# A change to a kernel

A Trainium2 kernel in raw Bass. Each change is traced through the code before it is run; then its result is given, and at the end why.

## The inputs

From the reference program:

~~~python
kernel_name = 'mk_cond_resid_d2_seqx_r8_dc9c1e'
~~~

The reference program's inputs, by name, type and shape:

~~~text
x: float32 [32, 128, 128]
cond_1024: float32 [32, 128]
L0_cond_Wxz: float32 [128, 128]
L0_cond_bxz: float32 [128]
L0_cond_Whz: float32 [128, 128]
L0_cond_bhz: float32 [128]
L0_cond_Wxr: float32 [128, 128]
L0_cond_bxr: float32 [128]
L0_cond_Whr: float32 [128, 128]
L0_cond_bhr: float32 [128]
L0_cond_Wxh: float32 [128, 128]
L0_cond_bxh: float32 [128]
L0_cond_Whh: float32 [128, 128]
L0_cond_bhh: float32 [128]
L0_cond_Whq: float32 [128, 128]
L0_cond_bhq: float32 [128]
L1_cond_router_w: float32 [8, 128]
L1_cond_router_t_w: float32 [8, 128]
L1_cond_router_bias: float32 [8]
L1_cond_sw1: float32 [256, 128]
L1_cond_sw3: float32 [256, 128]
L1_cond_sw2: float32 [128, 256]
L1_cond_rw1: float32 [8, 64, 128]
L1_cond_rw2: float32 [8, 128, 64]
~~~

## The kernel

This version passes the check below.

~~~python
from contextlib import ExitStack
import concourse.bass as bass
from concourse import mybir
F32 = mybir.dt.float32
BF16 = mybir.dt.bfloat16
F16 = mybir.dt.float16
U32 = mybir.dt.uint32
ALU = mybir.AluOpType
ACT = mybir.ActivationFunctionType
AX_X = mybir.AxisListType.X
P = 128
B, T, C, E = 32, 128, 128, 8
GS = 8
GT = GS * B
GROUPS = T // GS
TILES = GT // P
PAIR_BANK = (0, 1, 2, 2)
SHARED = 2
PAIRS = 4
WARM_UP = 44
PROJECT = ((5, 0), (6, 1), (7, 1))
READ_OUT, ROUTER, TURN_GATES = (0, 0), (1, 1), (7, 2)
SHARED_HIDDEN = ((2, 1), (2, 2), (3, 1), (3, 2))
ROUTED_HIDDEN = ((0, 1), (2, 0), (4, 0), (5, 1))
OUT_SHARED = ((1, 0), (4, 1))
OUT_ROUTED = ((3, 0), (5, 2), (6, 0), (7, 0))
A_SLOTS = (READ_OUT, ROUTER) + SHARED_HIDDEN
IDLE_PRODUCTS = (3, 4)
EPS = 1e-9
EULER = 2.718281828459045
W_Q = 0
W_SW1 = W_Q + C
W_SW3 = W_SW1 + SHARED * P
W_RW1 = W_SW3 + SHARED * P
W_SW2 = W_RW1 + PAIRS * P
W_RW2 = W_SW2 + SHARED * C
W_ROUTER = W_RW2 + PAIRS * C
W_ROUTER_T = W_ROUTER + E
W_END = W_ROUTER_T + E
S_COND = 0
S_BHQ = S_COND + P
S_RBIAS = S_BHQ + 1
S_IOTA = S_RBIAS + TILES * E
S_BIAS_IN = S_IOTA + TILES * E
S_BIAS_REC = S_BIAS_IN + 3
S_END = S_BIAS_REC + 3
R_KEPT, R_UPD, H_RESET, Z_STATE, RW_END = (P * i for i in range(5))
def gru_moe_program(nc: bass.Bass, x_t, w_in, w_rec, w_moe, small, selectors, identity, gate_of_rows, out_t):
    with ExitStack() as ctx:
        def sb(name, shape, dtype=F32):
            return ctx.enter_context(nc.sbuf_tensor(name, shape, dtype))
        def sem(name):
            return ctx.enter_context(nc.semaphore(name))
        def bank(name):
            return ctx.enter_context(nc.psum_tensor(name, [P, 512], F32))
        x_ring = sb("x_ring", [P, 2, GT])
        w_in_sb = sb("w_in_sb", [P, 3 * P])
        w_rec_sb = sb("w_rec_sb", [P, 3 * P])
        w_scaled = sb("w_scaled", [P, RW_END])
        z_rest = sb("z_rest", [P, P])
        z_split = sb("z_split", [P, 3, P], BF16)
        moe_w = sb("moe_w", [P, W_END])
        small_sb = sb("small_sb", [P, S_END])
        sel_sb = sb("sel_sb", [3 * E, PAIRS, P], BF16)
        ident = sb("ident", [P, P], BF16)
        bias_sum = sb("bias_sum", [P, 3])
        bias_rest = sb("bias_rest", [P, 3])
        bias_part = sb("bias_part", [P, 3, 3], BF16)
        bias_t = sb("bias_t", [9, P], BF16)
        gate_rows = sb("gate_rows", [9, 3, GT], BF16)
        zeros = sb("zeros", [P, GT], BF16)
        table_out = sb("table_out", [P, 1])
        tanh_r = sb("tanh_r", [P, B])
        tanh_z = sb("tanh_z", [P, B])
        cand = sb("cand", [P, B])
        reset = sb("reset", [P, B])
        kept = sb("kept", [P, B])
        upd = sb("upd", [P, B])
        state_high = sb("state_high", [P, B], F16)
        state_low = sb("state_low", [P, B], F16)
        g_hist = sb("g_hist", [P, 2, GT])
        x1 = sb("x1", [P, 2, GT])
        silu_tanh = sb("silu_tanh", [P, SHARED, GT])
        silu_a = sb("silu_a", [P, SHARED, GT])
        hid_s = sb("hid_s", [P, 2, SHARED, GT])
        gelu = sb("gelu", [P, PAIRS, GT])
        hid_r = sb("hid_r", [P, PAIRS, GT])
        out_sb = sb("out_sb", [P, 2, GT])
        t_bias = sb("t_bias", [P, TILES, E])
        euler = sb("euler", [P, TILES, E])
        unit = sb("unit", [P, TILES, E])
        epsilon = sb("epsilon", [P, TILES])
        neg_logit = sb("neg_logit", [P, TILES, E])
        exp_neg = sb("exp_neg", [P, TILES, E])
        one_plus = sb("one_plus", [P, TILES, E])
        score = sb("score", [P, TILES, E])
        sel_score = sb("sel_score", [P, TILES, E])
        top8 = sb("top8", [P, TILES, 8])
        top8_at = sb("top8_at", [P, TILES, 8], U32)
        first = sb("first", [P, TILES, E])
        second = sb("second", [P, TILES, E])
        mask = sb("mask", [P, TILES, E])
        chosen = sb("chosen", [P, TILES, E])
        denom = sb("denom", [P, TILES])
        denom_eps = sb("denom_eps", [P, TILES])
        inverse = sb("inverse", [P, TILES])
        gate_scale = sb("gate_scale", [P, TILES])
        even_gate = sb("even_gate", [P, TILES])
        by_score = sb("by_score", [P, TILES, E])
        by_half = sb("by_half", [P, TILES, E])
        combine = sb("combine", [P, TILES, E])
        comb_rest = sb("comb_rest", [P, TILES, E])
        comb_parts = sb("comb_parts", [P, TILES, 3, E], BF16)
        comb_t = sb("comb_t", [3 * E, GT], BF16)
        bank_r, bank_z, bank_h = bank("bank_r"), bank("bank_z"), bank("bank_h")
        work = [bank("work0"), bank("work1"), bank("work2")]
        bank_o = bank("bank_o")
        bank_m = bank("bank_m")
        y_ps = bank_m[:, 0:GT]
        score_ps = bank_m[:, GT:GT + TILES * E]
        bias_ps = bank_m[0:9, 384:384 + P // 2].bitcast(BF16)
        comb_ps = bank_o[0:3 * E, GT:GT + GT // 2].bitcast(BF16)
        late_comb_ps = bank_m[0:3 * E, 384:384 + GT // 2].bitcast(BF16)
        small_loaded, w_in_loaded, w_rec_loaded, moe_loaded = sem("small_loaded"), sem("w_in_loaded"), sem("w_rec_loaded"), sem("moe_loaded")
        x_loaded, out_free = [sem("x_loaded0"), sem("x_loaded1")], [sem("out_free0"), sem("out_free1")]
        setup_step, zeroed, bias_split, bias_turned, bias_ready = sem("setup_step"), sem("zeroed"), sem("bias_split"), sem("bias_turned"), sem("bias_ready")
        w_reset_ready, w_gates_ready, w_z_ready = sem("w_reset_ready"), sem("w_gates_ready"), sem("w_z_ready")
        g_init, tb_ps_done, table_ready, moe_scaled = sem("g_init"), sem("tb_ps_done"), sem("table_ready"), sem("moe_scaled")
        r_pre, z_pre, h_pre = sem("r_pre"), sem("z_pre"), sem("h_pre")
        r_ready, z_ready, cand_ready = sem("r_ready"), sem("z_ready"), sem("cand_ready")
        reset_ready, kept_ready, upd_ready = sem("reset_ready"), sem("kept_ready"), sem("upd_ready")
        state_split = sem("state_split")
        half_zeroed = sem("half_zeroed")
        g_done = sem("g_done")
        y_done, scores_done, comb_t_done = sem("y_done"), sem("scores_done"), sem("comb_t_done")
        silu_pre, gelu_pre, out_done = sem("silu_pre"), sem("gelu_pre"), sem("out_done")
        silu_tanh_done, gelu_done, comb_copied = sem("silu_tanh_done"), sem("gelu_done"), sem("comb_copied")
        x1_done, silu_a_done, hid_s_done, hid_r_done = sem("x1_done"), sem("silu_a_done"), sem("hid_s_done"), sem("hid_r_done")
        final_done, late_gates_done = sem("final_done"), sem("late_gates_done")
        neg_done, score_done, top_done, top_at_done = sem("neg_done"), sem("score_done"), sem("top_done"), sem("top_at_done")
        picked_done, denom_done, inverse_done, scale_done = sem("picked_done"), sem("denom_done"), sem("inverse_done"), sem("scale_done")
        exp_done, one_plus_done, sel_done = sem("exp_done"), sem("one_plus_done"), sem("sel_done")
        constants_set, mask_done, denom_eps_done = sem("constants_set"), sem("mask_done"), sem("denom_eps_done")
        gated_done, combine_done, comb_rest_done, parts_done = sem("gated_done"), sem("combine_done"), sem("comb_rest_done"), sem("parts_done")
        def over_groups(eng, group):
            group(0, 0, 0)
            group(1, 1, 1)
            with eng.Fori(1, GROUPS // 2 - 1) as pair:
                group(pair * 2, 0, None)
                group(pair * 2 + 1, 1, None)
            group(GROUPS - 2, 0, GROUPS - 2)
            group(GROUPS - 1, 1, GROUPS - 1)
        def has_next(at):
            return at is None or at < GROUPS - 1
        def has_a(at):
            return at is None or at >= 1
        def has_b(at):
            return at is None or at >= 2
        def late_hidden(pair):
            return (bank_r, bank_z)[pair // 2][:, pair % 2 * GT:(pair % 2 + 1) * GT]
        def late_gate(pair):
            return (work[0], work[1], work[2], bank_h)[pair][:, 0:GT]
        block = ctx.enter_context(nc.Block())
        @block.sync
        def _(sp):
            for half in out_free:
                sp.sem_inc(half, 16)
            sp.dma_start(x_ring[:, 0, :], x_t[:, 0:GT]).then_inc(x_loaded[0], 16)
            sp.dma_start(w_in_sb[:, :], w_in).then_inc(w_in_loaded, 16)
            sp.dma_start(x_ring[:, 1, :], x_t[:, GT:2 * GT]).then_inc(x_loaded[1], 16)
            sp.dma_start(moe_w[:, :], w_moe).then_inc(moe_loaded, 16)
            sp.dma_start(sel_sb[:, :, :], selectors).then_inc(moe_loaded, 16)
            def store(k, parity):
                sp.wait_ge(final_done, k - 1)
                sp.dma_start(out_t[:, bass.ds((k - 2) * GT, GT)], out_sb[:, parity, :]).then_inc(out_free[parity], 16)
            def group(k, parity, at):
                if has_a(at) and has_next(at):
                    sp.wait_ge(x1_done, k)
                    sp.dma_start(x_ring[:, 1 - parity, :],
                                 x_t[:, bass.ds((k + 1) * GT, GT)]).then_inc(x_loaded[1 - parity], 16)
                if has_b(at):
                    store(k, parity)
            over_groups(sp, group)
            store(GROUPS, 0)
            store(GROUPS + 1, 1)
            for half in out_free:
                sp.wait_ge(half, 16 + 16 * GROUPS // 2)
        @block.tensor
        def _(pe):
            def recur(dst, col, weights, data):
                return pe.matmul(dst[:, col:col + B], w_scaled[:, weights:weights + P], data[:, :],
                                 start=False, stop=True, skip_group_check=True)
            def recur_z(col, data, part):
                for m in range(3 - part):
                    last = pe.matmul(bank_z[:, col:col + B], z_split[:, m, :], data[:, :],
                                     start=False, stop=True, skip_group_check=True)
                return last
            def project(dst, gate, parity, start=False):
                half = dst[:, parity * GT:(parity + 1) * GT]
                pe.matmul(half, w_in_sb[:, gate * P:(gate + 1) * P], x_ring[:, parity, :],
                          start=start, stop=True, skip_group_check=True)
                pe.matmul(half, bias_t[:, :], gate_rows[:, gate, :],
                          start=False, stop=True, skip_group_check=True)
            def keep_warm(n):
                for _ in range(n):
                    pe.matmul(bank_o[:, 0:GT], zeros[:, 0:P], zeros[:, :], start=True, stop=True)
            def weights(col, width=P):
                return moe_w[:, col:col + width]
            def read_out(k, a):
                pe.wait_ge(g_done, k * GS)
                pe.matmul(y_ps, weights(W_Q), g_hist[:, a, :], start=True, stop=True).then_inc(y_done, 1)
            def router(k, a, tile):
                if tile == 0:
                    pe.wait_ge(x1_done, k)
                mm = pe.matmul(score_ps[:, tile * E:(tile + 1) * E], x1[:, a, tile * P:(tile + 1) * P],
                               weights(W_ROUTER, E), start=True, stop=True)
                if tile == TILES - 1:
                    mm.then_inc(scores_done, 1)
            def shared_hidden(k, a, chunk, with_b, half):
                dst = work[chunk]
                if half == 0:
                    if with_b:
                        pe.wait_ge(hid_r_done, (k - 2) * PAIRS + chunk + 1)
                    pe.matmul(dst[:, 0:GT], weights(W_SW1 + chunk * P), x1[:, a, :], start=True, stop=True)
                else:
                    pe.matmul(dst[:, GT:2 * GT], weights(W_SW3 + chunk * P), x1[:, a, :],
                              start=True, stop=True).then_inc(silu_pre, 1)
            def routed_hidden(k, b, pair):
                if pair == 0:
                    pe.wait_ge(comb_copied, k - 1)
                    pe.wait_ge(hid_s_done, (k - 2) * SHARED + 1)
                elif pair == 1:
                    pe.wait_ge(hid_s_done, (k - 1) * SHARED)
                elif pair == 3:
                    pe.wait_ge(hid_r_done, (k - 2) * PAIRS + 3)
                dst = work[PAIR_BANK[pair]]
                pe.matmul(dst[:, GT:2 * GT], sel_sb[:, pair, :], comb_t[:, :], start=True, stop=True)
                pe.matmul(dst[:, 0:GT], weights(W_RW1 + pair * P), x1[:, b, :],
                          start=True, stop=True).then_inc(gelu_pre, 1)
            def out_shared(k, b, chunk):
                pe.matmul(bank_o[:, 0:GT], weights(W_SW2 + chunk * C), hid_s[:, b, chunk, :],
                          start=(chunk == 0), stop=False)
            def out_routed(k, pair):
                pe.wait_ge(hid_r_done, (k - 2) * PAIRS + pair + 1)
                mm = pe.matmul(bank_o[:, 0:GT], weights(W_RW2 + pair * C), hid_r[:, pair, :],
                               start=False, stop=(pair == PAIRS - 1))
                if pair == PAIRS - 1:
                    mm.then_inc(out_done, 1)
            def turn_gates(k, dst):
                pe.wait_ge(parts_done, k)
                for tile in range(TILES):
                    mm = pe.transpose(dst[:, tile * P:(tile + 1) * P],
                                      comb_parts[:, tile, :, :].rearrange("p m e -> p (m e)"), ident[:, :])
                mm.then_inc(comb_t_done, 1)
            pe.wait_ge(zeroed, 1)
            keep_warm(WARM_UP)
            pe.wait_ge(bias_split, 1)
            pe.transpose(bias_ps, bias_part[:, :, :].rearrange("p m g -> p (m g)"), ident[:, :]).then_inc(bias_turned, 1)
            pe.wait_ge(x_loaded[0], 16)
            pe.wait_ge(w_in_loaded, 16)
            pe.wait_ge(w_rec_loaded, 16)
            pe.wait_ge(bias_ready, 1)
            cond = small_sb[:, S_COND:S_COND + B]
            project(bank_r, 0, 0, start=True)
            pe.matmul(bank_r[:, 0:B], w_rec_sb[:, 0:P], cond,
                      start=False, stop=True, skip_group_check=True).then_inc(r_pre, 1)
            project(bank_z, 1, 0, start=True)
            pe.matmul(bank_z[:, 0:B], w_rec_sb[:, P:2 * P], cond,
                      start=False, stop=True, skip_group_check=True).then_inc(z_pre, 1)
            project(bank_h, 2, 0, start=True)
            pe.wait_ge(w_reset_ready, 1)
            def group(k, parity, at):
                a, b = 1 - parity, parity
                def fill(slot):
                    if has_next(at):
                        if slot == PROJECT[0]:
                            pe.wait_ge(x_loaded[1 - parity], x_count(k, parity))
                        if slot in PROJECT:
                            gate = PROJECT.index(slot)
                            if has_a(at):
                                pe.wait_ge(half_zeroed, (k - 1) * 3 + gate + 1)
                            project((bank_r, bank_z, bank_h)[gate], gate, 1 - parity)
                    if has_a(at):
                        if slot == READ_OUT:
                            read_out(k, a)
                        if slot == ROUTER:
                            router(k, a, 0)
                            router(k, a, 1)
                        if slot in SHARED_HIDDEN:
                            n = SHARED_HIDDEN.index(slot)
                            shared_hidden(k, a, n // 2, has_b(at), n % 2)
                    if has_b(at):
                        if slot in OUT_SHARED:
                            out_shared(k, b, OUT_SHARED.index(slot))
                        if slot in OUT_ROUTED:
                            out_routed(k, OUT_ROUTED.index(slot))
                        if slot in ROUTED_HIDDEN:
                            routed_hidden(k, b, ROUTED_HIDDEN.index(slot))
                    elif at is not None and slot[1] < 2 and not (has_a(at) and slot in A_SLOTS):
                        keep_warm(IDLE_PRODUCTS[slot[1]])
                    if has_a(at) and slot == TURN_GATES:
                        if has_b(at):
                            pe.wait_ge(final_done, k - 1)
                        turn_gates(k, comb_ps)
                for s in range(GS):
                    here = parity * GT + s * B
                    nxt = here + B if s < GS - 1 else (1 - parity) * GT
                    pe.wait_ge(reset_ready, k * GS + s + 1)
                    recur(bank_h, here, H_RESET, reset).then_inc(h_pre, 1)
                    if at == 0 and s == 0:
                        pe.wait_ge(w_gates_ready, 1)
                    if at == 0 and s == GS // 2:
                        pe.wait_ge(moe_scaled, 1)
                        pe.matmul(score_ps[:, 0:E], small_sb[:, S_COND:S_COND + P], weights(W_ROUTER_T, E),
                                  start=True, stop=True).then_inc(tb_ps_done, 1)
                    fill((s, 0))
                    if has_next(at) or s < GS - 1:
                        pe.wait_ge(kept_ready, k * GS + s + 1)
                        recur(bank_r, nxt, R_KEPT, kept)
                        pe.wait_ge(upd_ready, k * GS + s + 1)
                        recur(bank_r, nxt, R_UPD, upd).then_inc(r_pre, 1)
                    fill((s, 1))
                    if has_next(at) or s < GS - 1:
                        if at == 0 and s == 0:
                            pe.wait_ge(w_z_ready, 1)
                        if has_a(at) and has_next(at) and s == 5:
                            pe.wait_ge(half_zeroed, (k - 1) * 3 + 2)
                        for part, data in enumerate((state_high, state_low)):
                            pe.wait_ge(state_split, (k * GS + s) * 2 + part + 1)
                            mm = recur_z(nxt, data, part)
                        mm.then_inc(z_pre, 1)
                    fill((s, 2))
            def x_count(k, parity):
                return (k + 1 - (1 - parity)) * 8 + 16
            over_groups(pe, group)
            k, a, b = GROUPS, 1, 0
            read_out(k, a)
            routed_hidden(k, b, 0)
            pe.wait_ge(final_done, k - 2)
            out_shared(k, b, 0)
            router(k, a, 0)
            router(k, a, 1)
            routed_hidden(k, b, 1)
            routed_hidden(k, b, 2)
            out_shared(k, b, 1)
            for chunk in range(SHARED):
                shared_hidden(k, a, chunk, True, 0)
                shared_hidden(k, a, chunk, True, 1)
            out_routed(k, 0)
            out_routed(k, 1)
            routed_hidden(k, b, 3)
            out_routed(k, 2)
            out_routed(k, 3)
            for pair in range(PAIRS):
                mm = pe.matmul(late_hidden(pair), weights(W_RW1 + pair * P), x1[:, a, :], start=True, stop=True)
                if pair % 2:
                    mm.then_inc(gelu_pre, 2)
            pe.wait_ge(final_done, k - 1)
            pe.wait_ge(hid_s_done, k * SHARED)
            out_shared(k + 1, a, 0)
            out_shared(k + 1, a, 1)
            turn_gates(k, late_comb_ps)
            pe.wait_ge(comb_copied, k)
            for pair in range(PAIRS):
                pe.matmul(late_gate(pair), sel_sb[:, pair, :], comb_t[:, :], start=True, stop=True).then_inc(late_gates_done, 1)
            for pair in range(PAIRS):
                out_routed(k + 1, pair)
        @block.scalar
        def _(act):
            act.dma_start(small_sb[:, :], small).then_inc(small_loaded, 16)
            act.dma_start(ident[:, :], identity).then_inc(small_loaded, 16)
            act.dma_start(w_rec_sb[:, :], w_rec).then_inc(w_rec_loaded, 16)
            act.dma_start(gate_rows[:, :, :], gate_of_rows).then_inc(small_loaded, 16)
            act.wait_ge(zeroed, 1)
            act.activation(table_out[:, :], zeros[:, 0:1], ACT.Gelu).then_inc(table_ready, 1)
            def silu_gate(k, chunk):
                act.wait_ge(silu_pre, (k - 1) * SHARED + chunk + 1)
                act.activation(silu_tanh[:, chunk, :], work[chunk][:, 0:GT], ACT.Tanh, scale=0.5).then_inc(silu_tanh_done, 1)
            def gelu_of(k, pair, src):
                act.wait_ge(gelu_pre, (k - 2) * PAIRS + pair + 1)
                act.activation(gelu[:, pair, :], src, ACT.Gelu).then_inc(gelu_done, 1)
            def keep_gates(k, src):
                act.wait_ge(comb_t_done, k - 1)
                act.activation(comb_t[:, :], src, ACT.Copy).then_inc(comb_copied, 1)
            def zero_half(dst, parity):
                act.activation(dst[:, parity * GT:(parity + 1) * GT], zeros[:, :], ACT.Copy).then_inc(half_zeroed, 1)
            def group(k, parity, at):
                for s in range(GS):
                    col = parity * GT + s * B
                    act.wait_ge(r_pre, k * GS + s + 1)
                    act.activation(tanh_r[:, :], bank_r[:, col:col + B], ACT.Tanh, scale=0.5).then_inc(r_ready, 1)
                    if has_a(at) and has_next(at) and s == 4:
                        zero_half(bank_r, 1 - parity)
                    act.wait_ge(z_pre, k * GS + s + 1)
                    act.activation(tanh_z[:, :], bank_z[:, col:col + B], ACT.Tanh, scale=0.5).then_inc(z_ready, 1)
                    act.wait_ge(h_pre, k * GS + s + 1)
                    act.activation(cand[:, :], bank_h[:, col:col + B], ACT.Tanh).then_inc(cand_ready, 1)
                    if has_b(at) and s == 0:
                        keep_gates(k, comb_ps)
                    if has_a(at) and has_next(at) and s in (5, 7):
                        zero_half(bank_z if s == 5 else bank_h, 1 - parity)
                    if has_a(at) and s in (3, 4):
                        silu_gate(k, s - 3)
                    if has_b(at) and s in (1, 2, 4, 6):
                        pair = (1, 2, 4, 6).index(s)
                        gelu_of(k, pair, work[PAIR_BANK[pair]][:, 0:GT])
            over_groups(act, group)
            k = GROUPS
            keep_gates(k, comb_ps)
            for pair in range(3):
                gelu_of(k, pair, work[PAIR_BANK[pair]][:, 0:GT])
            for chunk in range(SHARED):
                silu_gate(k, chunk)
            gelu_of(k, 3, work[PAIR_BANK[3]][:, 0:GT])
            for pair in range(PAIRS):
                gelu_of(k + 1, pair, late_hidden(pair))
            keep_gates(k + 1, late_comb_ps)
        @block.vector
        def _(dve):
            done = [0]
            def then(ins):
                done[0] += 1
                ins.then_inc(setup_step, 1)
                dve.wait_ge(setup_step, done[0])
            dve.memset(zeros[:, :], 0.0).then_inc(zeroed, 1)
            dve.wait_ge(small_loaded, 48)
            then(dve.tensor_tensor(bias_sum[:, :], small_sb[:, S_BIAS_IN:S_BIAS_REC], small_sb[:, S_BIAS_REC:S_END], ALU.add))
            then(dve.tensor_copy(bias_part[:, 0, :], bias_sum[:, :]))
            then(dve.tensor_tensor(bias_rest[:, :], bias_sum[:, :], bias_part[:, 0, :], ALU.subtract))
            then(dve.tensor_copy(bias_part[:, 1, :], bias_rest[:, :]))
            dve.tensor_tensor(bias_part[:, 2, :], bias_rest[:, :], bias_part[:, 1, :], ALU.subtract).then_inc(bias_split, 1)
            dve.tensor_scalar(g_hist[:, 1, GT - B:GT], small_sb[:, S_COND:S_COND + B], 2.0, None, ALU.mult).then_inc(g_init, 1)
            dve.wait_ge(bias_turned, 1)
            dve.tensor_copy(bias_t[:, :], bias_ps).then_inc(bias_ready, 1)
            def scale_weights(dst, gate, factor):
                return dve.tensor_scalar(w_scaled[:, dst:dst + P], w_rec_sb[:, gate * P:(gate + 1) * P], factor, None, ALU.mult)
            dve.wait_ge(w_rec_loaded, 16)
            scale_weights(H_RESET, 2, 0.25).then_inc(w_reset_ready, 1)
            scale_weights(R_KEPT, 0, 0.25)
            scale_weights(R_UPD, 0, -0.5).then_inc(w_gates_ready, 1)
            def z_setup():
                whole = w_scaled[:, Z_STATE:Z_STATE + P]
                then(scale_weights(Z_STATE, 1, 0.5))
                then(dve.tensor_copy(z_split[:, 0, :], whole))
                then(dve.tensor_tensor(z_rest[:, :], whole, z_split[:, 0, :], ALU.subtract))
                then(dve.tensor_copy(z_split[:, 1, :], z_rest[:, :]))
                dve.tensor_tensor(z_split[:, 2, :], z_rest[:, :], z_split[:, 1, :], ALU.subtract).then_inc(w_z_ready, 1)
            def experts_setup():
                dve.wait_ge(moe_loaded, 32)
                then(dve.tensor_scalar(moe_w[:, W_Q:W_Q + C], moe_w[:, W_Q:W_Q + C], 0.5, None, ALU.mult))
                dve.tensor_scalar(moe_w[:, W_SW2:W_RW2], moe_w[:, W_SW2:W_RW2], 0.5, None, ALU.mult).then_inc(moe_scaled, 1)
            def keep_cond_scores():
                dve.wait_ge(tb_ps_done, 1)
                for tile in range(TILES):
                    ins = dve.tensor_copy(t_bias[:, tile, :], score_ps[:, 0:E])
                then(ins)
            def residual(k, a):
                dve.wait_ge(y_done, k)
                dve.scalar_tensor_tensor(out=x1[:, a, :], in0=y_ps, scalar=small_sb[:, S_BHQ:S_BHQ + 1],
                                         in1=x_ring[:, a, :], op0=ALU.add, op1=ALU.add).then_inc(x1_done, 1)
            def negate_logits(k):
                dve.wait_ge(scores_done, k)
                dve.scalar_tensor_tensor(out=neg_logit[:, :, :], in0=score_ps.rearrange("p (t e) -> p t e", e=E), scalar=-1.0,
                                         in1=t_bias[:, :, :], op0=ALU.mult, op1=ALU.subtract).then_inc(neg_done, 1)
            def sigmoid_scores(k):
                dve.wait_ge(one_plus_done, k)
                dve.reciprocal(score[:, :, :], one_plus[:, :, :]).then_inc(score_done, 1)
            def sort_scores():
                for tile in range(TILES):
                    ins = dve.max(top8[:, tile, :], sel_score[:, tile, :])
                ins.then_inc(top_done, 1)
            def sorted_experts():
                for tile in range(TILES):
                    ins = dve.max_index(top8_at[:, tile, :], top8[:, tile, :], sel_score[:, tile, :])
                ins.then_inc(top_at_done, 1)
            def pick_two(k):
                dve.wait_ge(top_at_done, k)
                iota = small_sb[:, S_IOTA:S_BIAS_IN].rearrange("p (t e) -> p t e", e=E)
                for n, pick in enumerate((first, second)):
                    ins = dve.tensor_tensor(pick[:, :, :], iota, top8_at[:, :, n:n + 1].broadcast_to([P, TILES, E]), ALU.is_equal)
                ins.then_inc(picked_done, 1)
            def sum_chosen(k):
                dve.wait_ge(mask_done, k)
                for tile in range(TILES):
                    ins = dve.tensor_tensor_reduce(chosen[:, tile, :], mask[:, tile, :], score[:, tile, :], 1.0, 0.0,
                                                   ALU.mult, ALU.add, denom[:, tile:tile + 1])
                ins.then_inc(denom_done, 1)
            def invert_sum(k):
                dve.wait_ge(denom_eps_done, k)
                dve.reciprocal(inverse[:, :], denom_eps[:, :]).then_inc(inverse_done, 1)
                dve.tensor_scalar(even_gate[:, :], denom[:, :], EPS, 0.5, ALU.is_le, ALU.mult)
            def scale_gates(k):
                dve.wait_ge(inverse_done, k)
                dve.scalar_tensor_tensor(out=gate_scale[:, :], in0=denom[:, :], scalar=EPS,
                                         in1=inverse[:, :], op0=ALU.is_gt, op1=ALU.mult).then_inc(scale_done, 1)
            def silu_first(k, chunk):
                dve.wait_ge(silu_tanh_done, (k - 1) * SHARED + chunk + 1)
                dve.scalar_tensor_tensor(out=silu_a[:, chunk, :], in0=silu_tanh[:, chunk, :], scalar=1.0,
                                         in1=work[chunk][:, 0:GT], op0=ALU.add, op1=ALU.mult).then_inc(silu_a_done, 1)
            def silu_second(k, a, chunk):
                dve.wait_ge(silu_a_done, (k - 1) * SHARED + chunk + 1)
                dve.tensor_tensor(hid_s[:, a, chunk, :], silu_a[:, chunk, :],
                                  work[chunk][:, GT:2 * GT], ALU.mult).then_inc(hid_s_done, 1)
            def gate_hidden(k, pair, gate):
                dve.wait_ge(gelu_done, (k - 2) * PAIRS + pair + 1)
                dve.tensor_tensor(hid_r[:, pair, :], gelu[:, pair, :], gate, ALU.mult).then_inc(hid_r_done, 1)
            def finish(k, b):
                dve.wait_ge(out_done, k - 1)
                dve.wait_ge(out_free[b], (k - b) * 8)
                dve.scalar_tensor_tensor(out=out_sb[:, b, :], in0=bank_o[:, 0:GT], scalar=1.0 / 3.0,
                                         in1=x1[:, b, :], op0=ALU.mult, op1=ALU.add).then_inc(final_done, 1)
            def group(k, parity, at):
                a, b = 1 - parity, parity
                def fill(slot):
                    if has_b(at) and slot == (0, 0):
                        silu_second(k - 1, b, 1)
                    if has_a(at):
                        if slot == (1, 0):
                            residual(k, a)
                        if slot == (2, 0):
                            negate_logits(k)
                        if slot == (4, 0):
                            silu_first(k, 0)
                            sigmoid_scores(k)
                            dve.wait_ge(sel_done, k)
                        if slot == (4, 1):
                            sort_scores()
                            dve.wait_ge(top_done, k)
                        if slot == (4, 2):
                            sorted_experts()
                        if slot == (5, 2):
                            pick_two(k)
                        if slot == (6, 0):
                            silu_first(k, 1)
                        if slot == (6, 1):
                            sum_chosen(k)
                        if slot == (6, 2):
                            invert_sum(k)
                        if slot == (7, 0):
                            scale_gates(k)
                            silu_second(k, a, 0)
                    pair = {(2, 0): 0, (3, 0): 1, (5, 0): 2, (6, 2): 3}.get(slot)
                    if has_b(at) and pair is not None:
                        gate_hidden(k, pair, work[PAIR_BANK[pair]][:, GT:2 * GT])
                    if has_b(at) and slot == (7, 2):
                        finish(k, b)
                for s in range(GS):
                    t = k * GS + s
                    before = g_hist[:, parity, (s - 1) * B:s * B] if s else g_hist[:, 1 - parity, GT - B:GT]
                    if at == 0 and s == 0:
                        dve.wait_ge(g_init, 1)
                    else:
                        dve.wait_ge(g_done, t)
                    dve.wait_ge(r_ready, t + 1)
                    dve.scalar_tensor_tensor(out=reset[:, :], in0=tanh_r[:, :], scalar=1.0, in1=before,
                                             op0=ALU.add, op1=ALU.mult).then_inc(reset_ready, 1)
                    fill((s, 0))
                    dve.wait_ge(z_ready, t + 1)
                    dve.scalar_tensor_tensor(out=kept[:, :], in0=tanh_z[:, :], scalar=1.0, in1=before,
                                             op0=ALU.add, op1=ALU.mult).then_inc(kept_ready, 1)
                    fill((s, 1))
                    dve.wait_ge(cand_ready, t + 1)
                    dve.scalar_tensor_tensor(out=upd[:, :], in0=tanh_z[:, :], scalar=1.0, in1=cand[:, :],
                                             op0=ALU.subtract, op1=ALU.mult).then_inc(upd_ready, 1)
                    state = g_hist[:, parity, s * B:(s + 1) * B]
                    dve.wait_ge(upd_ready, t + 1)
                    dve.scalar_tensor_tensor(out=state, in0=kept[:, :], scalar=0.5,
                                             in1=upd[:, :], op0=ALU.mult, op1=ALU.subtract).then_inc(g_done, 1)
                    dve.scalar_tensor_tensor(out=state_high[:, :], in0=kept[:, :], scalar=0.5,
                                             in1=upd[:, :], op0=ALU.mult, op1=ALU.subtract).then_inc(state_split, 1)
                    dve.wait_ge(state_split, t * 2 + 1)
                    dve.tensor_tensor(state_low[:, :], state, state_high[:, :], ALU.subtract).then_inc(state_split, 1)
                    if at == 0 and s == 0:
                        z_setup()
                    if at == 0 and s == GS // 4:
                        experts_setup()
                    if at == 0 and s == GS - 2:
                        keep_cond_scores()
                    fill((s, 2))
            over_groups(dve, group)
            k, a, b = GROUPS, 1, 0
            dve.wait_ge(final_done, k - 2)
            residual(k, a)
            silu_second(k - 1, b, 1)
            gate_hidden(k, 0, work[PAIR_BANK[0]][:, GT:2 * GT])
            negate_logits(k)
            for pair in (1, 2):
                gate_hidden(k, pair, work[PAIR_BANK[pair]][:, GT:2 * GT])
            for chunk in range(SHARED):
                silu_first(k, chunk)
            for chunk in range(SHARED):
                silu_second(k, a, chunk)
            gate_hidden(k, 3, work[PAIR_BANK[3]][:, GT:2 * GT])
            finish(k, b)
            sigmoid_scores(k)
            dve.wait_ge(sel_done, k)
            sort_scores()
            dve.wait_ge(top_done, k)
            sorted_experts()
            pick_two(k)
            sum_chosen(k)
            invert_sum(k)
            scale_gates(k)
            for pair in range(PAIRS):
                dve.wait_ge(late_gates_done, pair + 1)
                gate_hidden(k + 1, pair, late_gate(pair))
            finish(k + 1, a)
        @block.gpsimd
        def _(pool):
            pool.memset(euler[:, :, :], EULER)
            pool.memset(unit[:, :, :], 1.0)
            pool.memset(epsilon[:, :], EPS).then_inc(constants_set, 1)
            pool.wait_ge(constants_set, 1)
            def group(k, parity, at):
                if not has_a(at):
                    return
                route(k)
            def route(k):
                pool.wait_ge(neg_done, k)
                pool.tensor_tensor(exp_neg[:, :, :], euler[:, :, :], neg_logit[:, :, :], ALU.pow).then_inc(exp_done, 1)
                pool.wait_ge(exp_done, k)
                pool.tensor_tensor(one_plus[:, :, :], exp_neg[:, :, :], unit[:, :, :], ALU.add).then_inc(one_plus_done, 1)
                pool.wait_ge(score_done, k)
                rbias = small_sb[:, S_RBIAS:S_IOTA].rearrange("p (t e) -> p t e", e=E)
                pool.tensor_tensor(sel_score[:, :, :], score[:, :, :], rbias, ALU.add).then_inc(sel_done, 1)
                pool.wait_ge(picked_done, k)
                pool.tensor_tensor(mask[:, :, :], first[:, :, :], second[:, :, :], ALU.add).then_inc(mask_done, 1)
                pool.wait_ge(denom_done, k)
                pool.tensor_tensor(denom_eps[:, :], denom[:, :], epsilon[:, :], ALU.add).then_inc(denom_eps_done, 1)
                pool.wait_ge(scale_done, k)
                for out, data, scale in ((by_score, chosen, gate_scale), (by_half, mask, even_gate)):
                    pool.tensor_tensor(out[:, :, :], data[:, :, :],
                                       scale[:, :].rearrange("p (t e) -> p t e", e=1).broadcast_to([P, TILES, E]),
                                       ALU.mult).then_inc(gated_done, 1)
                pool.wait_ge(gated_done, k * 2)
                pool.tensor_tensor(combine[:, :, :], by_score[:, :, :], by_half[:, :, :], ALU.add).then_inc(combine_done, 1)
                pool.wait_ge(combine_done, k)
                def top(t):
                    return t[:, :, :].bitcast(BF16)[:, :, 1::2]
                pool.tensor_tensor(comb_rest[:, :, :], combine[:, :, :], top(combine), ALU.subtract).then_inc(comb_rest_done, 1)
                pool.tensor_copy(comb_parts[:, :, 0, :], top(combine))
                pool.wait_ge(comb_rest_done, k)
                pool.tensor_tensor(comb_parts[:, :, 2, :], comb_rest[:, :, :], top(comb_rest), ALU.subtract)
                pool.tensor_copy(comb_parts[:, :, 1, :], top(comb_rest)).then_inc(parts_done, 1)
            over_groups(pool, group)
            route(GROUPS)
def kernel(x, cond_1024, L0_cond_Wxz, L0_cond_bxz, L0_cond_Whz, L0_cond_bhz, L0_cond_Wxr, L0_cond_bxr, L0_cond_Whr,
           L0_cond_bhr, L0_cond_Wxh, L0_cond_bxh, L0_cond_Whh, L0_cond_bhh, L0_cond_Whq, L0_cond_bhq,
           L1_cond_router_w, L1_cond_router_t_w, L1_cond_router_bias, L1_cond_sw1, L1_cond_sw3, L1_cond_sw2,
           L1_cond_rw1, L1_cond_rw2):
    import ml_dtypes
    import numpy as np
    import concourse.bacc as _bacc
    from concourse.bass_utils import run_bass_kernel_spmd as _run
    def arr(a):
        return np.asarray(a)
    def side_by_side(*parts):
        return np.ascontiguousarray(np.concatenate(parts, axis=1))
    rw1 = arr(L1_cond_rw1).reshape(E * 64, C).T
    sw2 = arr(L1_cond_sw2).T.reshape(SHARED, P, C).transpose(1, 0, 2).reshape(P, SHARED * C)
    rw2 = arr(L1_cond_rw2).transpose(0, 2, 1).reshape(PAIRS, P, C).transpose(1, 0, 2).reshape(P, PAIRS * C)
    iota = np.tile(np.arange(E, dtype=np.float32), (P, TILES))
    chunk_of = np.arange(P) // 64
    select = np.zeros((3, E, PAIRS, P), ml_dtypes.bfloat16)
    for pair in range(PAIRS):
        for e in range(2):
            select[:, 2 * pair + e, pair, chunk_of == e] = 1
    arrays = {
        "x_t": np.ascontiguousarray(arr(x).transpose(2, 1, 0).reshape(C, T * B)),
        "w_in": side_by_side(arr(L0_cond_Wxr).T, arr(L0_cond_Wxz).T, arr(L0_cond_Wxh).T),
        "w_rec": side_by_side(arr(L0_cond_Whr).T, arr(L0_cond_Whz).T, arr(L0_cond_Whh).T),
        "w_moe": side_by_side(arr(L0_cond_Whq).T, arr(L1_cond_sw1).T, arr(L1_cond_sw3).T, rw1, sw2, rw2,
                              arr(L1_cond_router_w).T, arr(L1_cond_router_t_w).T),
        "small": side_by_side(np.tile(arr(cond_1024).T, (1, P // B)), arr(L0_cond_bhq)[:, None],
                              np.tile(arr(L1_cond_router_bias), (P, TILES)), iota,
                              np.stack([arr(L0_cond_bxr), arr(L0_cond_bxz), arr(L0_cond_bxh)], axis=1),
                              np.stack([arr(L0_cond_bhr), arr(L0_cond_bhz), arr(L0_cond_bhh)], axis=1)),
        "selectors": select.reshape(3 * E, PAIRS, P),
        "identity": np.eye(P, dtype=ml_dtypes.bfloat16),
        "gate_of_rows": np.repeat(np.tile(np.eye(3, dtype=ml_dtypes.bfloat16), (3, 1))[:, :, None], GT, axis=2),
    }
    nc = _bacc.Bacc("TRN2", target_bir_lowering=False, num_devices=1)
    args = [nc.dram_tensor(name, a.shape, mybir.dt.from_np(a.dtype), kind="ExternalInput").ap()
            for name, a in arrays.items()]
    out_t = nc.dram_tensor("out_t", (C, T * B), F32, kind="ExternalOutput").ap()
    gru_moe_program(nc, *args, out_t)
    result = _run(nc, [arrays], core_ids=[0])
    return np.ascontiguousarray(np.asarray(result.results[0]["out_t"]).reshape(C, T, B).transpose(2, 1, 0))
~~~

## The check

Each version is built for the chip and then run in the instruction-level simulator with its race detector on. The run must end, and the outputs must be finite and agree with the reference within bounds. A version can fail by a data race, a semaphore race, a deadlock, NaN or inf, wrong values, a read of memory that it has not written, or a refusal by the build. The simulator fills memory that was never written with NaN and refuses most reads of bytes that still belong to an earlier tile.

## Change 1, to the kernel above

~~~diff
--- before.py
+++ after.py
@@ -17,14 +17,14 @@
 PAIR_BANK = (0, 1, 2, 2)
 SHARED = 2
 PAIRS = 4
-WARM_UP = 44
+WARM_UP = (28, 5)
 PROJECT = ((5, 0), (6, 1), (7, 1))
 READ_OUT, ROUTER, TURN_GATES = (0, 0), (1, 1), (7, 2)
 SHARED_HIDDEN = ((2, 1), (2, 2), (3, 1), (3, 2))
 ROUTED_HIDDEN = ((0, 1), (2, 0), (4, 0), (5, 1))
 OUT_SHARED = ((1, 0), (4, 1))
 OUT_ROUTED = ((3, 0), (5, 2), (6, 0), (7, 0))
-A_SLOTS = (READ_OUT, ROUTER) + SHARED_HIDDEN
+A_SLOTS = (READ_OUT,) + SHARED_HIDDEN
 IDLE_PRODUCTS = (3, 4)
 EPS = 1e-9
 EULER = 2.718281828459045
@@ -44,7 +44,7 @@
 S_BIAS_IN = S_IOTA + TILES * E
 S_BIAS_REC = S_BIAS_IN + 3
 S_END = S_BIAS_REC + 3
-R_KEPT, R_UPD, H_RESET, Z_STATE, RW_END = (P * i for i in range(5))
+R_KEPT, R_UPD, H_RESET, RW_END = (P * i for i in range(4))
 def gru_moe_program(nc: bass.Bass, x_t, w_in, w_rec, w_moe, small, selectors, identity, gate_of_rows, out_t):
     with ExitStack() as ctx:
         def sb(name, shape, dtype=F32):
@@ -57,6 +57,7 @@
         w_in_sb = sb("w_in_sb", [P, 3 * P])
         w_rec_sb = sb("w_rec_sb", [P, 3 * P])
         w_scaled = sb("w_scaled", [P, RW_END])
+        z_whole = sb("z_whole", [P, P])
         z_rest = sb("z_rest", [P, P])
         z_split = sb("z_split", [P, 3, P], BF16)
         moe_w = sb("moe_w", [P, W_END])
@@ -123,7 +124,7 @@
         late_comb_ps = bank_m[0:3 * E, 384:384 + GT // 2].bitcast(BF16)
         small_loaded, w_in_loaded, w_rec_loaded, moe_loaded = sem("small_loaded"), sem("w_in_loaded"), sem("w_rec_loaded"), sem("moe_loaded")
         x_loaded, out_free = [sem("x_loaded0"), sem("x_loaded1")], [sem("out_free0"), sem("out_free1")]
-        setup_step, zeroed, bias_split, bias_turned, bias_ready = sem("setup_step"), sem("zeroed"), sem("bias_split"), sem("bias_turned"), sem("bias_ready")
+        setup_step, z_setup_step, zeroed, bias_split, bias_turned, bias_ready = sem("setup_step"), sem("z_setup_step"), sem("zeroed"), sem("bias_split"), sem("bias_turned"), sem("bias_ready")
         w_reset_ready, w_gates_ready, w_z_ready = sem("w_reset_ready"), sem("w_gates_ready"), sem("w_z_ready")
         g_init, tb_ps_done, table_ready, moe_scaled = sem("g_init"), sem("tb_ps_done"), sem("table_ready"), sem("moe_scaled")
         r_pre, z_pre, h_pre = sem("r_pre"), sem("z_pre"), sem("h_pre")
@@ -156,6 +157,8 @@
             return at is None or at >= 1
         def has_b(at):
             return at is None or at >= 2
+        def tail_bank(pair):
+            return bank_h if pair == 3 else work[PAIR_BANK[pair]]
         def late_hidden(pair):
             return (bank_r, bank_z)[pair // 2][:, pair % 2 * GT:(pair % 2 + 1) * GT]
         def late_gate(pair):
@@ -201,9 +204,9 @@
                           start=start, stop=True, skip_group_check=True)
                 pe.matmul(half, bias_t[:, :], gate_rows[:, gate, :],
                           start=False, stop=True, skip_group_check=True)
-            def keep_warm(n):
+            def keep_warm(n, dst=bank_o[:, 0:GT], start=True):
                 for _ in range(n):
-                    pe.matmul(bank_o[:, 0:GT], zeros[:, 0:P], zeros[:, :], start=True, stop=True)
+                    pe.matmul(dst, zeros[:, 0:P], zeros[:, :], start=start, stop=True, skip_group_check=True)
             def weights(col, width=P):
                 return moe_w[:, col:col + width]
             def read_out(k, a):
@@ -225,15 +228,15 @@
                 else:
                     pe.matmul(dst[:, GT:2 * GT], weights(W_SW3 + chunk * P), x1[:, a, :],
                               start=True, stop=True).then_inc(silu_pre, 1)
-            def routed_hidden(k, b, pair):
+            def routed_hidden(k, b, pair, dst=None):
                 if pair == 0:
                     pe.wait_ge(comb_copied, k - 1)
                     pe.wait_ge(hid_s_done, (k - 2) * SHARED + 1)
                 elif pair == 1:
                     pe.wait_ge(hid_s_done, (k - 1) * SHARED)
-                elif pair == 3:
+                elif pair == 3 and dst is None:
                     pe.wait_ge(hid_r_done, (k - 2) * PAIRS + 3)
-                dst = work[PAIR_BANK[pair]]
+                dst = dst or work[PAIR_BANK[pair]]
                 pe.matmul(dst[:, GT:2 * GT], sel_sb[:, pair, :], comb_t[:, :], start=True, stop=True)
                 pe.matmul(dst[:, 0:GT], weights(W_RW1 + pair * P), x1[:, b, :],
                           start=True, stop=True).then_inc(gelu_pre, 1)
@@ -253,9 +256,10 @@
                                       comb_parts[:, tile, :, :].rearrange("p m e -> p (m e)"), ident[:, :])
                 mm.then_inc(comb_t_done, 1)
             pe.wait_ge(zeroed, 1)
-            keep_warm(WARM_UP)
+            keep_warm(WARM_UP[0])
             pe.wait_ge(bias_split, 1)
             pe.transpose(bias_ps, bias_part[:, :, :].rearrange("p m g -> p (m g)"), ident[:, :]).then_inc(bias_turned, 1)
+            keep_warm(WARM_UP[1])
             pe.wait_ge(x_loaded[0], 16)
             pe.wait_ge(w_in_loaded, 16)
             pe.wait_ge(w_rec_loaded, 16)
@@ -280,6 +284,8 @@
                             if has_a(at):
                                 pe.wait_ge(half_zeroed, (k - 1) * 3 + gate + 1)
                             project((bank_r, bank_z, bank_h)[gate], gate, 1 - parity)
+                    elif slot in PROJECT:
+                        keep_warm(5, (bank_r, bank_z, bank_h)[PROJECT.index(slot)][:, 0:GT], start=False)
                     if has_a(at):
                         if slot == READ_OUT:
                             read_out(k, a)
@@ -296,8 +302,10 @@
                             out_routed(k, OUT_ROUTED.index(slot))
                         if slot in ROUTED_HIDDEN:
                             routed_hidden(k, b, ROUTED_HIDDEN.index(slot))
-                    elif at is not None and slot[1] < 2 and not (has_a(at) and slot in A_SLOTS):
+                    elif slot[1] < 2 and not (has_a(at) and slot in A_SLOTS) and slot not in PROJECT:
                         keep_warm(IDLE_PRODUCTS[slot[1]])
+                    if not has_next(at) and slot == TURN_GATES:
+                        read_out(GROUPS, parity)
                     if has_a(at) and slot == TURN_GATES:
                         if has_b(at):
                             pe.wait_ge(final_done, k - 1)
@@ -334,24 +342,20 @@
                 return (k + 1 - (1 - parity)) * 8 + 16
             over_groups(pe, group)
             k, a, b = GROUPS, 1, 0
-            read_out(k, a)
             routed_hidden(k, b, 0)
-            pe.wait_ge(final_done, k - 2)
-            out_shared(k, b, 0)
             router(k, a, 0)
             router(k, a, 1)
             routed_hidden(k, b, 1)
+            pe.wait_ge(final_done, k - 2)
+            out_shared(k, b, 0)
             routed_hidden(k, b, 2)
             out_shared(k, b, 1)
+            routed_hidden(k, b, 3, tail_bank(3))
             for chunk in range(SHARED):
                 shared_hidden(k, a, chunk, True, 0)
                 shared_hidden(k, a, chunk, True, 1)
-            out_routed(k, 0)
-            out_routed(k, 1)
-            routed_hidden(k, b, 3)
-            out_routed(k, 2)
-            out_routed(k, 3)
             for pair in range(PAIRS):
+                out_routed(k, pair)
                 mm = pe.matmul(late_hidden(pair), weights(W_RW1 + pair * P), x1[:, a, :], start=True, stop=True)
                 if pair % 2:
                     mm.then_inc(gelu_pre, 2)
@@ -407,11 +411,10 @@
             over_groups(act, group)
             k = GROUPS
             keep_gates(k, comb_ps)
-            for pair in range(3):
-                gelu_of(k, pair, work[PAIR_BANK[pair]][:, 0:GT])
+            for pair in range(PAIRS):
+                gelu_of(k, pair, tail_bank(pair)[:, 0:GT])
             for chunk in range(SHARED):
                 silu_gate(k, chunk)
-            gelu_of(k, 3, work[PAIR_BANK[3]][:, 0:GT])
             for pair in range(PAIRS):
                 gelu_of(k + 1, pair, late_hidden(pair))
             keep_gates(k + 1, late_comb_ps)
@@ -430,21 +433,14 @@
             then(dve.tensor_copy(bias_part[:, 1, :], bias_rest[:, :]))
             dve.tensor_tensor(bias_part[:, 2, :], bias_rest[:, :], bias_part[:, 1, :], ALU.subtract).then_inc(bias_split, 1)
             dve.tensor_scalar(g_hist[:, 1, GT - B:GT], small_sb[:, S_COND:S_COND + B], 2.0, None, ALU.mult).then_inc(g_init, 1)
-            dve.wait_ge(bias_turned, 1)
-            dve.tensor_copy(bias_t[:, :], bias_ps).then_inc(bias_ready, 1)
             def scale_weights(dst, gate, factor):
                 return dve.tensor_scalar(w_scaled[:, dst:dst + P], w_rec_sb[:, gate * P:(gate + 1) * P], factor, None, ALU.mult)
             dve.wait_ge(w_rec_loaded, 16)
             scale_weights(H_RESET, 2, 0.25).then_inc(w_reset_ready, 1)
             scale_weights(R_KEPT, 0, 0.25)
             scale_weights(R_UPD, 0, -0.5).then_inc(w_gates_ready, 1)
-            def z_setup():
-                whole = w_scaled[:, Z_STATE:Z_STATE + P]
-                then(scale_weights(Z_STATE, 1, 0.5))
-                then(dve.tensor_copy(z_split[:, 0, :], whole))
-                then(dve.tensor_tensor(z_rest[:, :], whole, z_split[:, 0, :], ALU.subtract))
-                then(dve.tensor_copy(z_split[:, 1, :], z_rest[:, :]))
-                dve.tensor_tensor(z_split[:, 2, :], z_rest[:, :], z_split[:, 1, :], ALU.subtract).then_inc(w_z_ready, 1)
+            dve.wait_ge(bias_turned, 1)
+            dve.tensor_copy(bias_t[:, :], bias_ps).then_inc(bias_ready, 1)
             def experts_setup():
                 dve.wait_ge(moe_loaded, 32)
                 then(dve.tensor_scalar(moe_w[:, W_Q:W_Q + C], moe_w[:, W_Q:W_Q + C], 0.5, None, ALU.mult))
@@ -570,8 +566,6 @@
                                              in1=upd[:, :], op0=ALU.mult, op1=ALU.subtract).then_inc(state_split, 1)
                     dve.wait_ge(state_split, t * 2 + 1)
                     dve.tensor_tensor(state_low[:, :], state, state_high[:, :], ALU.subtract).then_inc(state_split, 1)
-                    if at == 0 and s == 0:
-                        z_setup()
                     if at == 0 and s == GS // 4:
                         experts_setup()
                     if at == 0 and s == GS - 2:
@@ -582,25 +576,23 @@
             dve.wait_ge(final_done, k - 2)
             residual(k, a)
             silu_second(k - 1, b, 1)
-            gate_hidden(k, 0, work[PAIR_BANK[0]][:, GT:2 * GT])
             negate_logits(k)
-            for pair in (1, 2):
-                gate_hidden(k, pair, work[PAIR_BANK[pair]][:, GT:2 * GT])
-            for chunk in range(SHARED):
-                silu_first(k, chunk)
-            for chunk in range(SHARED):
-                silu_second(k, a, chunk)
-            gate_hidden(k, 3, work[PAIR_BANK[3]][:, GT:2 * GT])
-            finish(k, b)
+            for pair in range(PAIRS):
+                gate_hidden(k, pair, tail_bank(pair)[:, GT:2 * GT])
             sigmoid_scores(k)
+            silu_first(k, 0)
             dve.wait_ge(sel_done, k)
             sort_scores()
             dve.wait_ge(top_done, k)
             sorted_experts()
+            silu_first(k, 1)
             pick_two(k)
+            silu_second(k, a, 0)
             sum_chosen(k)
+            silu_second(k, a, 1)
             invert_sum(k)
             scale_gates(k)
+            finish(k, b)
             for pair in range(PAIRS):
                 dve.wait_ge(late_gates_done, pair + 1)
                 gate_hidden(k + 1, pair, late_gate(pair))
@@ -611,6 +603,17 @@
             pool.memset(unit[:, :, :], 1.0)
             pool.memset(epsilon[:, :], EPS).then_inc(constants_set, 1)
             pool.wait_ge(constants_set, 1)
+            done = [0]
+            def then(ins):
+                done[0] += 1
+                ins.then_inc(z_setup_step, 1)
+                pool.wait_ge(z_setup_step, done[0])
+            pool.wait_ge(w_rec_loaded, 16)
+            then(pool.tensor_scalar(z_whole[:, :], w_rec_sb[:, P:2 * P], 0.5, None, ALU.mult))
+            then(pool.tensor_copy(z_split[:, 0, :], z_whole[:, :]))
+            then(pool.tensor_tensor(z_rest[:, :], z_whole[:, :], z_split[:, 0, :], ALU.subtract))
+            then(pool.tensor_copy(z_split[:, 1, :], z_rest[:, :]))
+            pool.tensor_tensor(z_split[:, 2, :], z_rest[:, :], z_split[:, 1, :], ALU.subtract).then_inc(w_z_ready, 1)
             def group(k, parity, at):
                 if not has_a(at):
                     return
~~~

### Trace

1. The diff, hunk by hunk.
 - `WARM_UP` becomes (28, 5), `A_SLOTS` loses `ROUTER`, and `Z_STATE` leaves `w_scaled`. `z_whole` (512 B per partition) and the semaphore `z_setup_step` are new.
 - `tail_bank`: pair 3 of the tail uses `bank_h`.
 - `keep_warm` takes `dst` and `start`; `routed_hidden` takes `dst`.
 - PE `fill`: a new `elif slot in PROJECT` runs 5 zero products on `bank_r`, `bank_z`, `bank_h`; the idle condition changes; `read_out(GROUPS, parity)` moves to slot (7,2).
 - The PE, ACT and DVE tails are reordered.
 - DVE setup copies `bias_t` later; the z split moves from DVE to Pool.

2. Setup. Does everything still arrive before its reader? PE still waits `bias_ready`, and DVE posts it after `w_rec_loaded` and `bias_turned`. The five products after the transpose write `bank_o`, while `bias_ps` is in `bank_m`. No cycle exists: DVE's scaling needs only a DMA.

3. z split on Pool. `w_rec_loaded` reaches 16 from one DMA. Operands are SBUF only, so the rule that GpSimd cannot touch PSUM is respected. Chain: `z_whole` is written, step 1 awaited; part 0, step 2; `z_rest`, step 3; part 1, step 4; part 2 posts `w_z_ready`. PE waits `w_z_ready` at k=0, s=0 before the first `recur_z`. No remaining line names `Z_STATE`, and DVE's own `setup_step` count is taken when the Python runs, so it stays consistent.

4. Idle products in groups 0 and 1. At k=1, slot (1,1) now runs both the router (to `bank_m`) and four products into `bank_o[:, 0:GT]`. The only reader of `bank_o` near there is ACT's `keep_gates`, at k=2, after `turn_gates` at (7,2) of k=1. The middle trips have `has_b` true, so dropping `at is not None` changes nothing there. PROJECT slots project as before, since `has_next` holds.

5. The new `elif slot in PROJECT` runs only where `has_next(at)` is false: k=15, parity 1. ACT there reads columns 256 + 32s; the products write columns 0:256 of the same bank. Each bank needs an order between the two engines.
 - (5,0), `bank_r`: PE has waited `reset_ready` 126, which follows `r_ready` 126, so tanh_r of s=5 is over. The next read waits `r_pre` from a later PE product, and matmuls complete in program order. Ordered.
 - (6,1), `bank_z`: at s=6 the condition `has_next(at) or s < GS - 1` is true, so PE waited `upd_ready` 127, behind `z_ready` 127. The next tanh_z waits for the later `z_pre`. Ordered.
 - (7,1), `bank_h`: at s=7 that condition is `False or 7 < 7`, false. The waits `kept_ready` and `upd_ready` 128 are skipped.

6. Follow (7,1) on PE. After `reset_ready` 128 comes `recur(bank_h, here, H_RESET, reset).then_inc(h_pre, 1)`, which takes `h_pre` to 128. `fill((7,0))` runs `out_routed(15, 3)`, waiting `hid_r_done` 13·4+4 = 56. That increment comes from DVE's slot (6,2), before s=7. `fill((7,1))` then issues five products into `bank_h[:, 0:GT]`.
 ACT meanwhile does `act.wait_ge(h_pre, k * GS + s + 1)` = 128 and reads `bank_h[:, 480:512]` on all partitions. Does PE wait on anything after that read? The first such wait is `g_done` 128 in `read_out`, at (7,2), after the products. Nothing orders the read against the products.

7. Is sharing the bank with disjoint columns enough to matter? The Trainium skill's PSUM page says a TensorE write and a ScalarE read on one bank and quadrant collide even at disjoint columns, and that the guard must be by bank. Both accesses cover all four quadrants. The former code kept this order: `project` at (7,1) came after `upd_ready`, and an extra `half_zeroed` wait at s=5 protects `bank_z` where the columns are also disjoint. By time, `out_routed` stands between the increment and the products, so the read may often be over; that is timing, not an order. The data itself is unharmed in columns: zero products with `start=False` clear no bits.

8. Early `read_out(16, 1)`. It writes `y_ps` after `g_done` 128; DVE's reads of `bank_m` for k=15 at (1,0) and (2,0) precede that on DVE's queue. `turn_gates(15)` then needs `parts_done` 15 and `final_done` 14, neither of which depends on `y_done` 16. No cycle.

9. PE tail. Pair 0 waits `comb_copied` 15 and `hid_s_done` 29. The router waits `x1_done` 16, from `residual` behind `final_done` 14. Pair 1 waits `hid_s_done` 30, which DVE reaches after `residual` and before `negate_logits`. `out_shared(16, ..)` overwrites `bank_o` after `final_done` 14 and after ACT's `comb_copied` 15. Pair 3 fills both halves of `bank_h` after `g_done` 128, hence after the last cand read. `shared_hidden` waits `hid_r_done` 57 and 58 for its two banks.

10. `gelu` reuse. `late_hidden` 0 and 1 now post `gelu_pre` after `hid_r_done` 58 only. Can ACT overwrite `gelu` too early? `gelu_of(17, 0)` and `(17, 1)` overwrite slots 0 and 1, whose readers are counted in 58; slots 2 and 3 wait for the increment behind 60. Closed.

11. DVE tail. `silu_first(16, 0)` waits `silu_tanh_done` 31; ACT reaches it after the four gelus, which PE feeds without needing DVE beyond `hid_s_done` 30. `silu_second` takes `hid_s_done` to 32, `finish(16)` waits `out_done` 15 and `out_free[0]` 128 = 16 + 7·16. The late gates overwrite `work` and `bank_h` after `parts_done` 16, which follows `scale_gates` and so both `silu_second` reads and pair 3's gate. Ordered.

12. Weighing. Waits and counts add up, values are kept, and the tail holds. The one exposed place is slot (7,1) of group 15: PE writes `bank_h` while ACT's last candidate read of that bank is unordered with it. It is present in the program on every run, though actual overlap depends on timing. The forecast is a PSUM bank conflict reported as a race, with some chance that the check sees only the disjoint columns or a finished read.

Verdict before the run: it fails with a data race (chance of passing: 27 in 100).

### Result

The version failed with a data race.

~~~text
PsumBankConflict: PSUM bank conflict (core 0): Activation READ(bank_h) and the earlier PE WRITE(bank_h) both use PSUM bank 2, partitions 0-31, and nothing orders them: the earlier instruction is PE instruction #1573 and engine Activation is only synchronized with PE instructions through #1567.
Prior Instruction I-1283 :  PE Matmult out=[dt.float32@bank_h_set:[[512, 128], [1, 256]]] in=[dt.bfloat16@zeros_set:[[256, 128], [1, 256]], dt.bfloat16@zeros_set:[[256, 128], [1, 128]]] start_tensor_calc=False stop_tensor_calc=True tile_size=(128, 128) tile_position=(0, 0) 
Current Instruction I-1795 : ACT Activation wait:S[h_pre]>=128 out=[dt.float32@cand_set:[[32, 128], [1, 32]]] in=[dt.float32@bank_h_set+480:[[512, 128], [1, 32]], 0, 1, 0] func=ActivationFunctionType.Tanh  update:S[cand_ready]++1
~~~

## Trying a fix

Step 6 found it: the message's PE write, `zeros` into `bank_h` columns 0:256, is slot (7,1) of group 15. The Activation read at column 480 waits `h_pre` 128; Activation is synchronized only through PE #1567, not #1573. PE needs `cand_ready` 128 before these products.

~~~diff
--- before.py
+++ after.py
@@ -286,4 +286,6 @@
                             project((bank_r, bank_z, bank_h)[gate], gate, 1 - parity)
                     elif slot in PROJECT:
+                        if slot == PROJECT[2]:
+                            pe.wait_ge(cand_ready, (k + 1) * GS)
                         keep_warm(5, (bank_r, bank_z, bank_h)[PROJECT.index(slot)][:, 0:GT], start=False)
                     if has_a(at):
~~~

The branch runs only at `k` = 15, so the wait asks for 128, the total that ACT's candidate reads post. That read needs `r_pre`, `z_pre` and `h_pre` 128, all posted by PE before slot (7,1), so no cycle arises. The products at (5,0) and (6,1) are already ordered against their banks. The remaining risk is a fault in the reordered tail that this stop hid; its counts and bank hand-overs add up when recounted. Chance of passing: 89 in 100.

The patched version passed the check.

The run confirms that waiting for `cand_ready` 128 before the `bank_h` products satisfies the check, and that no further fault shows in the simulator; it was not run on a chip. The wait is a real order, so the patch cures the fault. It gives up the overlap of those five products with the last candidate read. Issuing them after the `g_done` 128 wait in `read_out` would be another place.

## Why change 1 failed

The rule that decides the case comes from the message and from the Trainium skill's PSUM page: accesses of two engines to a PSUM bank must be ordered by bank and quadrant, even at disjoint columns. Before the change, group 15 issued no product into `bank_h` at slot (7,1), because `has_next(at)` is false there; in the other groups `project` at that slot stood behind `upd_ready`.

On a chip the overlap depends on timing, but in the failing version nothing excludes it; the skill says that a collision raises an error and mostly corrupts the read, here the candidate that feeds the last state. Chip behaviour: not run.

The trace in hindsight. The forecast was right. Step 6 decided it: the skipped waits at s=7, `h_pre` 128, `hid_r_done` 56 and columns 480:512 all recount. Step 7 supplied the bank rule.

Also recounted: `reset_ready` 126, `upd_ready` 127, `hid_s_done` 29, 30 and 32, `hid_r_done` 57 and 58, `silu_tanh_done` 31, `out_free` 128.

The result settles step 12's doubt: the checker counts disjoint columns of one bank and judges order, not timing. The patched version leaves the (5,0) and (6,1) products and the reordered tail unchanged and passes, which supports steps 5 and 8 to 11 in the simulator.

To carry over. When matmuls, filler included, are issued into a PSUM bank that another engine reads, check that some wait orders them against each of those reads on every path, such as a last group that skips waits which the other groups make, even if the columns are disjoint.
